# A change to a kernel

A Trainium2 kernel in raw Bass. Each change is traced through the code before it is run; then its result is given, and at the end why.

## The inputs

From the reference program:

~~~python
kernel_name = 'mk_macaron_d1_jaxref_r8_f296b4'
~~~

The reference program's inputs, by name, type and shape:

~~~text
L0_attn_x: float32 [4, 512, 128]
L0_attn_wq: float32 [128, 16, 64]
L0_attn_bq: float32 [16, 64]
L0_attn_wk: float32 [128, 16, 64]
L0_attn_bk: float32 [16, 64]
L0_attn_wv: float32 [128, 16, 64]
L0_attn_bv: float32 [16, 64]
L0_attn_wo: float32 [16, 64, 128]
L0_attn_bo: float32 [128]
L0_ffn_gate_w: float32 [128, 8]
L0_ffn_gate_b: float32 [8]
L0_ffn_w1: float32 [8, 128, 512]
L0_ffn_b1: float32 [8, 512]
L0_ffn_w2: float32 [8, 512, 128]
L0_ffn_b2: float32 [8, 128]
L0_ffn_ln_g: float32 [128]
L0_ffn_ln_b: float32 [128]
~~~

## The kernel

This version passes the check below. Parts that the changes do not touch are left out, as marked.

~~~python
from contextlib import ExitStack
import concourse.bass as bass
from concourse import mybir
ALU = mybir.AluOpType
ACT = mybir.ActivationFunctionType
F32 = mybir.dt.float32
F32R = mybir.dt.float32r
AX_X = mybir.AxisListType.X
P = 128
TILES = 16
TB = 8
BLK = TB * P
BANK = 512
E = 8
HC = 4
HP = 8
NB = 4
ST = 4
WU = 11
TEMP = 0.9
# ... lines 21 to 98 stand in the diff
    steps = timeline()
    place, ring_use, uses, kinds = {}, {}, {"A": 0, "C": 0}, {}
    feature_use = {}
    for st in steps:
        k = st[0]
# ... lines 104 to 110 stand in the diff
        if k in ("K", "Q"):
            feature_use[st] = len(feature_use)
    assert set(place) == set(steps) and len(place) == len(steps)
    at = {st: i for i, st in enumerate(steps)}
    c_uses_before_attention = sum(1 for st, (r, _) in ring_use.items() if r == "C" and at[st] < at[("attention",)])
    ctx = ExitStack()
    with ctx:
        def sb(name, shape, dt=F32, scope=ctx):
            return scope.enter_context(nc.sbuf_tensor(name, shape, dt))
        def sem(name):
            return ctx.enter_context(nc.semaphore(name))
        x = sb("x", [P, TILES, P])
        xh = sb("xh", [P, 2, BLK], F32R)
        xl = sb("xl", [P, 2, BLK], F32R)
        Wh = sb("Wh", [P, E, 2, BANK], F32R)
        Wl = sb("Wl", [P, E, 2, BANK], F32R)
        Ah = sb("Ah", [P, 3, 2 * BANK], F32R)
# ... lines 128 to 133 stand in the diff
        ksum = sb("ksum", [P, HP * 16])
        tok = sb("tok", [P, TB, P])
        ident = sb("ident", [P, P])
        pick = sb("pick", [48, HP, P], F32R)
# ... lines 138 to 144 left out
        gb = sb("gb", [P, E])
# ... lines 146 to 151 left out
        gL = sb("gL", [P, TB, E])
        gA = sb("gA", [P, TB, E])
        gB = sb("gB", [P, TB, E])
        gS = sb("gS", [P, TB, E])
        gX = sb("gX", [P, TB, E])
        gm1 = sb("gm1", [P, TB])
        gm2 = sb("gm2", [P, TB])
        gsum = sb("gsum", [P, TB])
        probs = sb("probs", [P, E, TB])
# ... lines 161 to 171 stand in the diff
        R = sb("R", [P, 2, 2 * BANK])
        X = sb("X", [P, 2, 2 * BANK])
        km = sb("km", [P, 2, 2 * BANK])
        qm = sb("qm", [P, HP, BANK])
        z2 = sb("z2", [48, BANK], F32R)
        oT = acc[:, 0, 0:BANK]
        zr = oT[0:16, :]
        psA = ctx.enter_context(nc.psum_tensor("psA", [P, 2, 2 * BANK], F32))
        psB = ctx.enter_context(nc.psum_tensor("psB", [P, 2, BANK], F32))
        psC = ctx.enter_context(nc.psum_tensor("psC", [P, 2, BANK], F32))
        table = nc.dram_tensor("gate_table", [4, E * TB, P], F32, kind="Internal").ap()
        def ps(st):
            ring, n = ring_use[st]
            return psA[:, n % 2, :] if ring == "A" else psC[:, :, :].rearrange("p a n -> p (a n)")
# ... lines 186 to 192 left out
        att_loaded = sem("att_loaded")
# ... lines 194 to 198 left out
        hi_split = sem("hi_split")
        w_ready = sem("w_ready")
        gw_ready = sem("gw_ready")
        cols_ready = sem("cols_ready")
        full = {"A": sem("fullA"), "C": sem("fullC")}
        b_full = sem("b_full")
        b_free = sem("b_free")
        stats_ready = sem("stats_ready")
        rstd_ready = sem("rstd_ready")
        tok_ready = sem("tok_ready")
# ... lines 209 to 214 stand in the diff
        pT_ready = sem("pT_ready")
        hid_ready = sem("hid_ready")
        hl_ready = sem("hl_ready")
        down_done = sem("down_done")
# ... lines 219 to 222 left out
        R_ready = sem("R_ready")
        X_ready = sem("X_ready")
        feature_ready = sem("feature_ready")
        v_ready = sem("v_ready")
        kv_done = sem("kv_done")
        kvd_ready = sem("kvd_ready")
        kvT_ready = sem("kvT_ready")
        G_ready = sem("G_ready")
        den_full = sem("den_full")
        den_read = sem("den_read")
        z_ready = sem("z_ready")
        qz_ready = sem("qz_ready")
        out_done = sem("out_done")
        oT_ready = sem("oT_ready")
        dve_chain = sem("dve_chain")
        pool_chain = sem("pool_chain")
        def wait_full(eng, st):
            ring, n = ring_use[st]
            eng.wait_ge(full[ring], n + 1)
        def wait_left(eng, st):
            kind, a = st[0], st[1:]
# ... lines 244 to 250 stand in the diff
                "K": (R_ready, place[st] + 1),
                "V": (v_ready, place[st] + 1),
                "Q": (X_ready, feature_use.get(st, 0) + 1),
                "kvT": (kvT_ready, place[st] + 1),
                "G": (G_ready, place[st] + 1),
                "z": (qz_ready, place[st] + 1),
                "oT": (x_ready, x_writes.get(st, 0)),
            }[kind]
            eng.wait_ge(done, n)
        def wait_free(eng, st):
            ring, n = ring_use[st]
            slots = 2 if ring == "A" else 1
            if n >= slots:
                wait_left(eng, used_by[ring, n - slots])
        def expert_no(r, b, e):
            return (2 * (r == FFN2) + b) * E + e
        def blocks_before(r, b):
# ... lines 268 to 273 stand in the diff
                x_writes[st] = len(x_writes) + 1
        tok_writes = {}
        for st in steps:
            if st[0] == "norm":
                tok_writes[st] = sum(k[0] == "norm" for k in tok_writes) + 1
        used_by = {v: st for st, v in ring_use.items()}
        last_c = used_by["C", c_uses_before_attention - 1]
        block = ctx.enter_context(nc.Block())
        @block.sync
        def _(sp):
# ... lines 284 to 287 left out
            sp.dma_start(x[:, 0:TB, :], x_v[:, 0:TB, :]).then_inc(x_loaded[0], 16)
            sp.dma_start(gw[:, :], gate_w).then_inc(small_loaded, 16)
            sp.dma_start(gb[:, :], gate_b.partition_broadcast(P)).then_inc(small_loaded, 16)
            sp.dma_start(rows[0:32, :], b1.rearrange("e (c k) -> (e c) k", k=P)).then_inc(rows_loaded, 16)
            sp.dma_start(rows[32:40, :], b2).then_inc(rows_loaded, 16)
            sp.dma_start(rows[40:48, :], bq.rearrange("(c j) m -> c (j m)", j=2)).then_inc(rows_loaded, 16)
            sp.dma_start(rows[48:49, :], bo.rearrange("(a d) -> a d", a=1)).then_inc(rows_loaded, 16)
            for st in steps:
                kind, a = st[0], st[1:]
                if kind == "W":
                    u, = a
                    if u >= 2:
                        sp.wait_ge(w_ready, u - 1)
                    s = stage[:, u % 2, :, :]
                    if u < E:
                        sp.dma_start(s[:, 0, :], w1[u]).then_inc(stage_loaded[u % 2], 16)
                        sp.dma_start(s[:, 1, :].rearrange("k (c d) -> k c d", c=HC), w2_v[u]).then_inc(stage_loaded[u % 2], 16)
                    else:
                        sp.dma_start(s.rearrange("p a n -> p (a n)"), att_w[u - E]).then_inc(stage_loaded[u % 2], 32)
                    if u == 1:
                        sp.dma_start(x[:, TB:TILES, :], x_v[:, TB:TILES, :]).then_inc(x_loaded[1], 16)
                        sp.dma_start(gain[:, :], ln_g.partition_broadcast(P)).then_inc(ln_loaded, 16)
# ... lines 310 to 317 stand in the diff
                    sp.dma_start(table[n], pT[:, :]).then_inc(table_stored, 16)
                elif kind == "down" and a[2] % HC == 0:
                    r, b, s = a
                    e = s // HC
                    g = expert_no(r, b, e)
                    sp.wait_ge(table_stored, 16 * (blocks_before(r, b) + 1))
                    if g >= 2:
                        sp.wait_ge(b_free, 2 * (g - 1))
# ... lines 326 to 332 stand in the diff
                    sp.dma_start(out_v[:, b * TB:(b + 1) * TB, :], x[:, b * TB:(b + 1) * TB, :]).then_inc(stored, 16)
            sp.wait_ge(stored, 32)
        @block.tensor
        def _(pe):
            def split3(o, ah, al, bh, bl, start, stop):
                nc.tensor.matmul(o, ah, bh, start=start, stop=False)
                nc.tensor.matmul(o, ah, bl, start=False, stop=False)
                return nc.tensor.matmul(o, al, bh, start=False, stop=stop)
            for st in steps:
                kind, a = st[0], st[1:]
                if st in ring_use:
                    wait_free(pe, st)
                if kind == "bias":
                    pe.wait_ge(rows_loaded, 64)
                    pe.wait_ge(consts_ready, 1)
                    nc.tensor.transpose(ps(st)[:, 0:49], rows[:, :], ident[0:49, 0:49]).then_inc(full["C"], 1)
                elif kind == "xT":
# ... lines 350 to 364 stand in the diff
                        th = xh[:, b, t * P:(t + 1) * P]
                        tl = xl[:, b, t * P:(t + 1) * P]
                        nc.tensor.matmul(o, th, gwh[:, :], start=True, stop=False)
# ... lines 368 to 383 stand in the diff
                    wl = Wl[:, e, 0, c * P:(c + 1) * P]
                    for j in range(2):
                        cs = slice(j * BANK, (j + 1) * BANK)
                        last = split3(ps(st)[:, cs], wh, wl, xh[:, b, cs], xl[:, b, cs], True, True)
                    last.then_inc(full["A"], 1)
                elif kind == "down":
                    r, b, s = a
                    e, c = divmod(s, HC)
                    g = expert_no(r, b, e)
                    k = blocks_before(r, b) * E * HC + s
                    pe.wait_ge(hl_ready, k + 1)
                    if r == FFN2 and b == 0 and s == 0:
                        pe.wait_ge(kvd_ready, NB)
                    wh = Wh[:, e, 1, c * P:(c + 1) * P]
                    wl = Wl[:, e, 1, c * P:(c + 1) * P]
                    for j in range(2):
# ... lines 400 to 406 stand in the diff
                elif kind == "accT":
                    r, b, ring = a
                    pe.wait_ge(acc_added, (blocks_before(r, b) + 1) * E)
                    for t in range(TB):
                        last = nc.tensor.transpose(ps(st)[:, t * P:(t + 1) * P], acc[:, b, t * P:(t + 1) * P], ident[:, :])
                    last.then_inc(full[ring], 1)
                elif kind in ("K", "V"):
# ... lines 414 to 420 stand in the diff
                    for j in range(2):
                        cs = slice(j * BANK, (j + 1) * BANK)
                        last = split3(ps(st)[:, cs], xh[:, n // 2, ts_], xl[:, n // 2, ts_], Ah[:, u, cs], Al[:, u, cs], True, True)
                    last.then_inc(full["A"], 1)
                elif kind == "Q":
                    n, j = a
                    cs = slice((n % 2) * BANK, (n % 2 + 1) * BANK)
                    for q in range(2):
                        c = 2 * j + q
                        last = split3(ps(st)[:, q * BANK:(q + 1) * BANK], Ah[:, 0, c * P:(c + 1) * P], Al[:, 0, c * P:(c + 1) * P],
                                      xh[:, n // 2, cs], xl[:, n // 2, cs], True, True)
                    last.then_inc(full["A"], 1)
                elif kind == "kv":
                    n, i = a
                    ti = ST * n + i
                    pe.wait_ge(feature_ready, feature_use[("K", n, i)] + 1)
# ... lines 437 to 440 left out
                    if i == 0 and n > 0:
                        pe.wait_ge(kvd_ready, n)
# ... lines 443 to 446 left out
                elif kind == "kvT":
                    n, = a
                    pe.wait_ge(kvd_ready, n + 1)
                    for c in range(HP):
                        last = nc.tensor.transpose(ps(st)[:, c * P:(c + 1) * P], kvd[:, c, :], ident[:, :])
                    last.then_inc(full["A"], 1)
                elif kind == "G":
                    n, = a
                    pe.wait_ge(kvT_ready, n + 1)
                    pe.wait_ge(att_loaded, 48)
                    for c in range(HP):
                        last = nc.tensor.matmul(ps(st)[:, c * P:(c + 1) * P], kvTs[:, c, :], wo_sb[:, c, :], start=True, stop=True)
                    last.then_inc(full["A"], 1)
                elif kind == "den":
                    n, = a
                    pe.wait_ge(kvd_ready, n + 1)
                    pe.wait_ge(feature_ready, feature_use[("Q", n, 3)] + 1)
                    if n > 0:
                        pe.wait_ge(oT_ready, n)
# ... lines 466 to 468 left out
                    last.then_inc(den_full, 1)
                elif kind == "z":
                    n, j = a
                    pe.wait_ge(z_ready, n + 1)
                    for q in range(2):
                        c = 2 * j + q
                        last = nc.tensor.matmul(ps(st)[:, q * BANK:(q + 1) * BANK], pick[:, c, :], z2[:, :], start=True, stop=True)
                    last.then_inc(full["A"], 1)
                elif kind == "out":
                    n, j = a
                    pe.wait_ge(qz_ready, HP // 2 * n + j + 1)
                    pe.wait_ge(G_ready, n + 1)
                    if j == 0:
# ... lines 482 to 489 stand in the diff
                    for t in range(ST):
                        last = nc.tensor.transpose(ps(st)[:, t * P:(t + 1) * P], oT[:, t * P:(t + 1) * P], ident[:, :])
                    last.then_inc(full["A"], 1)
        @block.scalar
# ... lines 494 to 500 stand in the diff
                    wait_full(act, st)
                    nc.scalar.copy(cols[:, :], ps(st)[:, 0:49]).then_inc(cols_ready, 1)
                elif kind == "xT":
# ... lines 504 to 512 stand in the diff
                    nc.scalar.activation(gX[:, :, :], gB[:, :, :], ACT.Exp, scale=1.0 / TEMP).then_inc(exp_ready, 1)
                elif kind == "up":
                    r, b, s = a
                    k = blocks_before(r, b) * E * HC + s
                    if k == 0:
# ... lines 518 to 528 stand in the diff
                    wait_full(act, st)
                    earlier = [s2 for s2 in steps[:at[st]] if s2[0] == "xT"]
                    act.wait_ge(full[ring_use[earlier[-1]][0]], ring_use[earlier[-1]][1] + 1)
                    if place[st]:
                        act.wait_ge(x_ready, x_writes[[s2 for s2 in steps[:at[st]] if s2[0] == "addin"][-1]])
                    nc.scalar.copy(tok[:, :, :].rearrange("p t d -> p (t d)"), ps(st)).then_inc(acc_in_tok, 1)
                elif kind == "attention":
                    act.wait_ge(down_done, 2 * E * HC)
                    act.wait_ge(hl_ready, 2 * E * HC)
                    act.wait_ge(acc_added, 2 * E)
                    act.wait_ge(w_ready, WU)
                elif kind == "K":
# ... lines 541 to 543 left out
                    if k >= 2:
                        act.wait_ge(feature_ready, k - 1)
                    nc.scalar.activation(X[:, k % 2, :], R[:, k % 2, :], ACT.Exp)
                    nc.scalar.activation(R[:, k % 2, :], R[:, k % 2, :], ACT.Relu).then_inc(X_ready, 1)
                elif kind == "Q":
# ... lines 549 to 551 left out
                    act.wait_ge(feature_ready, k - 1)
                    for q in range(2):
                        cs = slice(q * BANK, (q + 1) * BANK)
                        bias = cols[:, 40 + 2 * j + q:41 + 2 * j + q]
# ... lines 556 to 558 left out
                elif kind == "kvout":
# ... lines 560 to 562 left out
                    if n > 0:
                        act.wait_ge(den_full, n)
                    for hf in range(2):
                        ps_ = slice(64 * hf, 64 * hf + 64)
                        B3 = psB[ps_, :, 0:3 * (P + 1)].rearrange("p a (c m) -> p a c m", c=3)
                        C2 = psC[ps_, 0, 0:2 * (P + 1)].rearrange("p (c m) -> p c m", c=2)
                        cs = slice(64 * hf, 64 * hf + 64)
                        nc.scalar.copy(kvd[ps_, 0:6, cs].rearrange("p (a c) m -> p a c m", a=2), B3[:, :, :, cs])
                        nc.scalar.copy(kvd[ps_, 6:8, cs], C2[:, :, cs])
                        nc.scalar.copy(ksum[ps_, hf:hf + 91:18].rearrange("p (a c) -> p a c", a=2), B3[:, :, :, P])
                        last = nc.scalar.copy(ksum[ps_, 108 + hf:108 + hf + 19:18], C2[:, :, P])
                    last.then_inc(kvd_ready, 1)
                elif kind == "kvT":
                    n, = a
                    wait_full(act, st)
                    nc.scalar.copy(kvTs[:, :, :].rearrange("p c m -> p (c m)"), ps(st)).then_inc(kvT_ready, 1)
                elif kind == "G":
# ... lines 580 to 595 stand in the diff
            link_count = [0]
            def link(ins):
                link_count[0] += 1
                ins.then_inc(dve_chain, 1)
                dve.wait_ge(dve_chain, link_count[0])
            def block_stats(src):
                for t in range(TB):
                    last = nc.vector.bn_stats(bst[:, t, :], src(t))
                link(last)
# ... lines 605 to 607 left out
            def bc(v):
                return v.unsqueeze(2).to_broadcast([P, TB, E])
            for st in steps:
                kind, a = st[0], st[1:]
                if kind == "W" and a[0] == 0:
                    dve.wait_ge(small_loaded, 32)
                    link(nc.vector.tensor_copy(gwh[:, :], gw[:, :]))
                    nc.vector.tensor_tensor(gwl[:, :], gw[:, :], gwh[:, :].bitcast(F32), ALU.subtract).then_inc(gw_ready, 2)
                elif kind == "stats":
                    r, b = a
                    if r == FFN1:
                        dve.wait_ge(x_loaded[b], 16)
# ... lines 620 to 629 stand in the diff
                    earlier = [s2 for s2 in steps[:at[st]] if s2[0] == "xT"]
                    if earlier:
                        dve.wait_ge(full[ring_use[earlier[-1]][0]], ring_use[earlier[-1]][1] + 1)
                    for t in range(TB):
                        last = nc.vector.tensor_scalar(tok[:, t, :], x[:, b * TB + t, :], mv[:, t, 0:1], rstd[:, t:t + 1],
                                                       ALU.subtract, ALU.mult)
                    last.then_inc(tok_ready, 1)
                elif kind == "xT":
                    r, b, ring = a
# ... lines 639 to 662 stand in the diff
                    link(nc.vector.tensor_reduce(gsum[:, :], gA[:, :, :], AX_X, ALU.add))
                    link(nc.vector.reciprocal(gsum[:, :], gsum[:, :]))
                    nc.vector.tensor_tensor(probs[:, :, :].rearrange("p e t -> p t e"), gA[:, :, :], bc(gsum[:, :]),
                                            ALU.mult).then_inc(probs_ready, 1)
                elif kind == "probsT":
                    wait_full(dve, st)
                    if place[st]:
                        dve.wait_ge(table_stored, 16 * place[st])
                    nc.vector.tensor_copy(pT[:, :], ps(st)[0:E * TB, 0:P]).then_inc(pT_ready, 1)
                elif kind == "up":
# ... lines 673 to 681 stand in the diff
                    e = s // HC
                    g = expert_no(r, b, e)
                    k = blocks_before(r, b) * E * HC + s
                    dve.wait_ge(pb_loaded[g % 2], 16 * (g // 2 + 1))
                    if e == 0 and (r, b) != (FFN1, 0) and (r, b) != (FFN1, 1):
                        pr = ("accT", FFN1, b, "A" if b else "C")
                        dve.wait_ge(full[pr[3]], ring_use[pr][1] + 1)
                    if g >= 2:
                        dve.wait_ge(acc_added, g - 1)
                    for j in range(2):
                        cs = slice(j * BANK, (j + 1) * BANK)
                        if j == 0:
                            dve.wait_ge(b_full, g + 1)
                        else:
                            dve.wait_ge(down_done, k + 1)
# ... lines 697 to 700 left out
                elif kind == "accT":
                    r, b, ring = a
                    dve.wait_ge(acc_in_tok, place[st] + 1)
                    block_stats(lambda t: tok[:, t, :])
                elif kind == "addin":
                    r, b = a
                    me = [s2 for s2 in steps if s2[0] == "accT" and s2[1:3] == (r, b)][0]
                    dve.wait_ge(rstd_ready, 1 + sum(s2[0] in ("accT", "stats") for s2 in steps[:at[me]]))
# ... lines 709 to 712 left out
                    link(nc.vector.tensor_tensor(tok[:, :, :], tok[:, :, :], gain[:, :].unsqueeze(1).to_broadcast([P, TB, P]),
                                                 ALU.mult))
                    xb = x[:, b * TB:(b + 1) * TB, :]
                    dve.wait_ge(x_shifted, blocks_before(r, b) + 1)
                    nc.vector.tensor_tensor(xb, xb, tok[:, :, :], ALU.add).then_inc(x_ready, 1)
                elif kind == "attention":
                    dve.wait_ge(down_done, 2 * E * HC)
                    dve.wait_ge(acc_added, 2 * E)
                    dve.wait_ge(w_ready, WU)
                    dve.wait_ge(att_loaded, 48)
                    link(nc.vector.memset(z2[:, :].bitcast(F32), 0.0))
                elif kind == "K":
# ... lines 725 to 730 stand in the diff
                    ti = ST * n + i
                    wait_full(dve, st)
                    if ti >= 2:
                        dve.wait_ge(kv_done, ti - 1)
                    nc.vector.tensor_tensor(vt[:, ti % 2, :, 0:P], ps(st).rearrange("p (c m) -> p c m", c=HP),
                                            bkv[:, 1, :].rearrange("p (c m) -> p c m", c=HP), ALU.add).then_inc(v_ready, 1)
                elif kind in ("Kf", "Qf"):
# ... lines 738 to 740 left out
                    if kind == "Kf":
                        ti = ST * n + i
                        if ti >= 2:
                            dve.wait_ge(kv_done, ti - 1)
# ... lines 745 to 766 stand in the diff
                    q2 = qm[:, 2 * j:2 * j + 2, :].rearrange("p c n -> p (c n)")
                    nc.vector.tensor_tensor(q2, q2, ps(st), ALU.mult).then_inc(qz_ready, 1)
                elif kind == "oT":
                    n, = a
                    wait_full(dve, st)
                    xb = x[:, ST * n:ST * (n + 1), :]
# ... lines 773 to 779 stand in the diff
            def link(ins):
                link_count[0] += 1
                ins.then_inc(pool_chain, 1)
                pool.wait_ge(pool_chain, link_count[0])
            link(nc.gpsimd.memset(ident[:, :], 0.0))
            link(nc.gpsimd.affine_select(out=ident[:, :], in_=ident[:, :], compare_op=ALU.not_equal, fill=1.0, base=0,
                                         pattern=[[-1, P]], channel_multiplier=1))
            nc.gpsimd.memset(half[:, :], -0.5)
            link(nc.gpsimd.memset(hid[0:48, 0, :], 0.0))
            for row in (0, 32):
                v = hid[0:48, 0, :].rearrange("k (c j m) -> k c j m", c=HP, j=2)
# ... lines 791 to 798 left out
            for st in steps:
# ... lines 800 to 809 left out
                if kind == "W" and a[0] > 0:
# ... lines 811 to 816 left out
                    if u == 1:
                        pool.wait_ge(w_ready, 1)
                    nc.gpsimd.tensor_tensor(l, s, h.bitcast(F32), ALU.subtract).then_inc(w_ready, 1)
# ... lines 820 to 825 left out
                elif kind == "down" and a[2] % HC == HC - 1:
# ... lines 827 to 834 left out
                    else:
                        nc.gpsimd.tensor_tensor(acc[:, b, :], acc[:, b, :], gated[:, g % 2, :], ALU.add).then_inc(acc_added, 1)
# ... lines 837 to 840 left out
def kernel(**inputs):
# ... lines 842 to 847 left out
    for name in _INS:
        a = _np.ascontiguousarray(inputs[name])
        arrays[f"in_{name}_dram"] = a
        args.append(nc.dram_tensor(f"in_{name}_dram", a.shape, _mybir.dt.from_np(a.dtype), kind="ExternalInput").ap())
    for i, (shape, dtype) in enumerate(_OUTS):
        dt = _mybir.dt.from_np(_np.dtype(dtype))
        args.append(nc.dram_tensor(f"out_{i}_dram", shape, dt, kind="ExternalOutput").ap())
# ... lines 855 to 858 left out
~~~

## The check

Each version is built for the chip and then run in the instruction-level simulator with its race detector on. The run must end, and the outputs must be finite and agree with the reference within bounds. A version can fail by a data race, a semaphore race, a deadlock, NaN or inf, wrong values, a read of memory that it has not written, or a refusal by the build. The simulator fills memory that was never written with NaN and refuses most reads of bytes that still belong to an earlier tile. The race detector takes semaphore waits and drains, with what follows from them, as order. Queue order serves between TensorE's matmuls and transposes, except in the row-tile case below; on another engine it does not order a compute instruction's write after an earlier compute instruction's read, whatever the distance. It also counts as data races, when nothing orders them, two engines on one PSUM bank and 32-partition quadrant, reads included; two matmuls from different row tiles of one tiling mode into one bank and quadrant; and two Pool instructions in which different Q7 cores both read or both write the same 16 partitions, the cores being counted from each operand's start partition. A wait on an engine's compute instruction covers its earlier compute instructions. Most reads of SBUF or PSUM bytes last written under another tensor's name are refused, padding included.

## Change 1, to the kernel above

~~~diff
--- before.py
+++ after.py
@@ -21,78 +21,107 @@
 LN_EPS = 1e-5
 ATT_EPS = 1e-6
 FAR = -3.0e38
+LAG = 2
+HS = LAG + 1
 FFN1, ATT, FFN2 = 0, 1, 2
 def timeline():
     t = []
-    def norm(r, b):
-        t.extend([("stats", r, b), ("norm", r, b)])
-    def gate(r, b):
-        t.extend([("gate", r, b), ("probs", r, b), ("probsT", r, b)])
-    def ffn(r, b, between):
-        for s in range(E * HC):
+    unfinished = []
+    def feature(*st):
+        t.append(st)
+        if st[0] == "K":
+            t.append(("V", *st[1:]))
+        finish()
+        unfinished.append(("Kf" if st[0] == "K" else "Qf", *st[1:]))
+    def finish():
+        while unfinished:
+            t.append(unfinished.pop())
+    def rank(r, b, first, last):
+        t.extend(("rank", r, b, i) for i in range(first, last))
+    def ffn(r, first, between):
+        for k in range(first, 2 * E * HC):
+            b, s = divmod(k, E * HC)
             t.append(("up", r, b, s))
-            t.extend(between.get(s, ()))
-            if s > 0:
-                t.append(("down", r, b, s - 1))
-            elif b == 1:
-                t.append(("down", r, 0, E * HC - 1))
-    def kv_steps(n, i):
-        t.extend([("K", n, i), ("V", n, i), ("Kf", n, i)])
-        if i:
-            t.append(("kv", n, i - 1))
-    def head(n):
-        kv_steps(n, 0)
-        kv_steps(n, 1)
-    def middle(n):
-        kv_steps(n, 2)
-        kv_steps(n, 3)
-        t.extend([("Q", n, 0), ("kv", n, 3), ("kvout", n), ("Q", n, 1), ("Qf", n, 0), ("Q", n, 2), ("Qf", n, 1),
-                  ("kvT", n), ("Q", n, 3), ("Qf", n, 2), ("Qf", n, 3), ("G", n), ("den", n)])
-    def tail(n):
-        t.extend([("z", n, 0), ("z", n, 1), ("out", n, 0), ("z", n, 2), ("out", n, 1), ("z", n, 3),
-                  ("out", n, 2), ("out", n, 3), ("outc", n)])
-    t += [("W", 0), ("W", 1)]
-    t += [("stats", FFN1, 0), ("bias",), ("norm", FFN1, 0), ("xT", FFN1, 0, "C"), ("gate", FFN1, 0), ("probs", FFN1, 0)]
-    between = {4 * e: [("W", e + 2)] for e in range(E)}
-    between[0] += [("probsT", FFN1, 0)]
-    between[24] += [("W", 10)]
-    between[5] = [("stats", FFN1, 1)]
-    between[6] = [("norm", FFN1, 1), ("xT", FFN1, 1, "C")]
-    between[9] = [("gate", FFN1, 1)]
-    between[10] = [("probs", FFN1, 1)]
-    between[11] = [("probsT", FFN1, 1)]
+            t.extend(between.get((b, s), ()))
+            if k >= LAG:
+                t.append(("down", r, *divmod(k - LAG, E * HC)))
+        t.extend(("down", r, *divmod(k, E * HC)) for k in range(2 * E * HC - LAG, 2 * E * HC))
+    t += [("W", 0), ("stats", FFN1, 0), ("bias",), ("norm", FFN1, 0), ("W0",), ("W", 1), ("xT", FFN1, 0, "C"),
+          ("gate", FFN1, 0, "C")]
+    rank(FFN1, 0, 0, 2)
+    between = {(0, HC * e): [("W", e + 2)] for e in range(E)}
+    between[0, 0] += [("rank", FFN1, 0, 2), ("rank", FFN1, 0, 3), ("probs", FFN1, 0)]
+    between[0, 1] = [("probsT", FFN1, 0, "C")]
+    between[0, 30] = [("W", 10)]
+    between[0, 6] = [("stats", FFN1, 1)]
+    between[0, 7] = [("norm", FFN1, 1)]
+    between[0, 9] = [("xT", FFN1, 1, "C")]
+    between[0, 10] = [("gate", FFN1, 1, "C")]
+    for i in range(4):
+        between.setdefault((0, 12 + i), []).append(("rank", FFN1, 1, i))
+    between[0, 17] = [("probs", FFN1, 1)]
+    between[0, 18] = [("probsT", FFN1, 1, "C")]
+    between[1, 2] = [("kvbias",)]
+    between[1, 4] = [("accT", FFN1, 0, "C")]
+    between[1, 7] = [("addin", FFN1, 0)]
+    between[1, 10] = [("stats", ATT, 0)]
+    between[1, 12] = [("norm", ATT, 0)]
+    between[1, 14] = [("xT", ATT, 0, "C")]
     ffn(FFN1, 0, between)
-    ffn(FFN1, 1, {4: [("accT", FFN1, 0, "C")], 6: [("addin", FFN1, 0)], 8: [("stats", ATT, 0)],
-                  10: [("norm", ATT, 0), ("xT", ATT, 0, "C")]})
-    t.append(("down", FFN1, 1, E * HC - 1))
     t.append(("attention",))
-    head(0)
-    t += [("accT", FFN1, 1, "A")]
-    middle(0)
+    feature("K", 0, 0)
+    feature("K", 0, 1)
+    feature("Q", 0, 0)
+    t += [("kv", 0, 0), ("accT", FFN1, 1, "A")]
+    feature("K", 0, 2)
+    feature("Q", 0, 1)
+    t += [("kv", 0, 1)]
+    feature("K", 0, 3)
     t += [("addin", FFN1, 1)]
-    head(1)
-    t += [("denz", 0)]
-    tail(0)
-    t += [("stats", ATT, 1), ("norm", ATT, 1)]
-    middle(1)
-    t += [("oT", 0), ("xT", ATT, 1, "A")]
-    head(2)
-    t += [("denz", 1)]
-    tail(1)
-    middle(2)
-    t += [("oT", 1), ("stats", FFN2, 0)]
-    head(3)
-    t += [("denz", 2), ("norm", FFN2, 0)]
-    tail(2)
-    t += [("xT", FFN2, 0, "A")]
-    middle(3)
-    t += [("oT", 2), ("denz", 3)]
-    tail(3)
-    t += [("oT", 3), ("ffn2",), ("gate", FFN2, 0), ("probs", FFN2, 0)]
-    ffn(FFN2, 0, {0: [("probsT", FFN2, 0)], 2: [("stats", FFN2, 1)], 4: [("norm", FFN2, 1), ("xT", FFN2, 1, "C")],
-                  7: [("gate", FFN2, 1)], 8: [("probs", FFN2, 1)], 9: [("probsT", FFN2, 1)]})
-    ffn(FFN2, 1, {4: [("accT", FFN2, 0, "C")], 6: [("addin", FFN2, 0)]})
-    t += [("down", FFN2, 1, E * HC - 1), ("accT", FFN2, 1, "C"), ("addin", FFN2, 1)]
+    feature("Q", 0, 2)
+    t += [("kv", 0, 2)]
+    feature("Q", 0, 3)
+    t += [("kv", 0, 3), ("kvout", 0)]
+    for n in range(NB - 1):
+        m = n + 1
+        feature("K", m, 0)
+        t += [("kvT", n), ("den", n), ("denz", n, 0)]
+        feature("K", m, 1)
+        t += [("kv", m, 0), ("denz", n, 1), ("G", n)]
+        feature("K", m, 2)
+        t += [("kv", m, 1), ("z", n, 0), ("z", n, 1), ("out", n, 0)]
+        feature("Q", m, 0)
+        t += [("z", n, 2), ("out", n, 1)]
+        feature("Q", m, 1)
+        t += [("z", n, 3), ("out", n, 2)]
+        feature("K", m, 3)
+        feature("Q", m, 2)
+        t += [("out", n, 3), ("outc", n), ("kv", m, 2)]
+        if n == 0:
+            t += [("stats", ATT, 1)]
+        feature("Q", m, 3)
+        if n == 0:
+            t += [("norm", ATT, 1), ("xT", ATT, 1, "A")]
+        if n == 2:
+            t += [("xT", FFN2, 0, "A")]
+        t += [("oT", n), ("kv", m, 3), ("kvout", m)]
+        if n == 1:
+            t += [("stats", FFN2, 0), ("norm", FFN2, 0)]
+    n = NB - 1
+    finish()
+    t += [("gate", FFN2, 0, "A"), ("kvT", n), ("den", n), ("denz", n, 0), ("denz", n, 1), ("G", n)]
+    rank(FFN2, 0, 0, 2)
+    t += [("z", n, 0), ("z", n, 1), ("out", n, 0)]
+    rank(FFN2, 0, 2, 4)
+    t += [("z", n, 2), ("out", n, 1), ("probs", FFN2, 0), ("z", n, 3), ("out", n, 2), ("probsT", FFN2, 0, "A"), ("out", n, 3),
+          ("outc", n), ("oT", n), ("ffn2",)]
+    between = {(0, 2): [("stats", FFN2, 1)], (0, 4): [("norm", FFN2, 1)], (0, 6): [("xT", FFN2, 1, "C")],
+               (0, 7): [("gate", FFN2, 1, "C")], (0, 14): [("probs", FFN2, 1)], (0, 15): [("probsT", FFN2, 1, "C")],
+               (1, 4): [("accT", FFN2, 0, "C")], (1, 7): [("addin", FFN2, 0)]}
+    for i in range(4):
+        between[0, 10 + i] = [("rank", FFN2, 1, i)]
+    ffn(FFN2, 0, between)
+    t += [("accT", FFN2, 1, "C"), ("addin", FFN2, 1)]
     return t
 def kernel_body(nc: bass.Bass, x_in, wq, bq, wk, bk, wv, bv, wo, bo, gate_w, gate_b,
                         w1, b1, w2, b2, ln_g, ln_b, out):
@@ -104,7 +133,7 @@
         place[st] = kinds.get(k, 0)
         kinds[k] = place[st] + 1
         ring = st[-1] if st[-1] in ("A", "C") else (
-            "A" if k in ("up", "K", "V", "Q", "kvT", "G", "z", "oT") else "C" if k in ("bias", "gate", "probsT") else None)
+            "A" if k in ("up", "K", "V", "Q", "kvT", "G", "z", "oT") else "C" if k == "bias" else None)
         if ring:
             ring_use[st] = (ring, uses[ring])
             uses[ring] += 1
@@ -128,6 +157,7 @@
         Al = sb("Al", [P, 3, 2 * BANK], F32R)
         wo_sb = sb("wo_sb", [P, HP, P])
         bkv = sb("bkv", [P, 2, 2 * BANK])
+        stage = bkv[:, :, :].rearrange("p s (a n) -> p s a n", a=2)
         acc = sb("acc", [P, 2, BLK])
         vt = sb("vt", [P, 2, HP, P + 1])
         kvd = sb("kvd", [P, HP, P])
@@ -161,11 +191,10 @@
         pT = sb("pT", [E * TB, P])
         ffn_only = ExitStack()
         pb = sb("pb", [P, 2, BLK], scope=ffn_only)
+        hh = sb("hh", [P, HS, BLK], F32R, scope=ffn_only)
         hid = sb("hid", [P, 2, BLK], scope=ffn_only)
-        hh = sb("hh", [P, 2, BLK], F32R, scope=ffn_only)
-        hl = sb("hl", [P, 2, BLK], F32R, scope=ffn_only)
+        hl = sb("hl", [P, HS, BLK], F32R, scope=ffn_only)
         gated = sb("gated", [P, 2, BLK], scope=ffn_only)
-        stage = sb("stage", [P, 2, 2, BANK], scope=ffn_only)
         ffn_only.close()
         kvTs = sb("kvTs", [P, HP, P])
         Gs = sb("Gs", [P, HP, P])
@@ -209,6 +238,7 @@
         x_shifted = sem("x_shifted")
         xh_ready = sem("xh_ready")
         xT_ready = sem("xT_ready")
+        logits_read = sem("logits_read")
         logits_ready = sem("logits_ready")
         exp_ready = sem("exp_ready")
         probs_ready = sem("probs_ready")
@@ -244,7 +274,7 @@
             done, n = {
                 "bias": (cols_ready, 1),
                 "xT": (xT_ready, place[st] + 1),
-                "gate": (logits_ready, place[st] + 1),
+                "gate": (logits_read, place[st] + 1),
                 "probsT": (pT_ready, place[st] + 1),
                 "up": (hid_ready, place[st] + 1),
                 "accT": (acc_in_tok, place[st] + 1),
@@ -268,6 +298,10 @@
             return 2 * (r == FFN2) + b
         def x_parts(r, b):
             return {FFN1: None, ATT: ("addin", FFN1, b), FFN2: ("oT", 2 * b + 1)}[r]
+        def xT_place(r, b):
+            return place[next(st for st in place if st[:3] == ("xT", r, b))]
+        def last_use(*kinds_blocks):
+            return max(n for st, (ring, n) in ring_use.items() if ring == "A" and any(st[:len(k)] == k for k in kinds_blocks)) + 1
         x_writes = {}
         for st in steps:
             if st[0] in ("addin", "oT"):
@@ -310,8 +344,10 @@
                         sp.dma_start(shift[:, :], ln_b.partition_broadcast(P)).then_inc(ln_loaded, 16)
                     if u == 8:
                         sp.dma_start(wo_sb[:, :, :], wo.rearrange("(c j) m d -> (j m) c d", j=2)).then_inc(att_loaded, 16)
-                        sp.dma_start(bkv[:, 0, :], bk.rearrange("h m -> (h m)").partition_broadcast(P)).then_inc(att_loaded, 16)
-                        sp.dma_start(bkv[:, 1, :], bv.rearrange("h m -> (h m)").partition_broadcast(P)).then_inc(att_loaded, 16)
+                elif kind == "kvbias":
+                    sp.wait_ge(w_ready, WU)
+                    sp.dma_start(bkv[:, 0, :], bk.rearrange("h m -> (h m)").partition_broadcast(P)).then_inc(att_loaded, 16)
+                    sp.dma_start(bkv[:, 1, :], bv.rearrange("h m -> (h m)").partition_broadcast(P)).then_inc(att_loaded, 16)
                 elif kind == "probsT":
                     n = place[st]
                     sp.wait_ge(pT_ready, n + 1)
@@ -326,7 +362,7 @@
                     row = table[blocks_before(r, b), e * TB:(e + 1) * TB, :].rearrange("t p -> (t p)")
                     sp.dma_start(pb[:, g % 2, :], row.partition_broadcast(P)).then_inc(pb_loaded[g % 2], 16)
                 elif kind == "ffn2":
-                    sp.wait_ge(out_done, NB)
+                    sp.wait_ge(out_done, NB * HP // 2)
                 elif kind == "addin" and a[0] == FFN2:
                     b = a[1]
                     sp.wait_ge(x_ready, x_writes[st])
@@ -350,15 +386,15 @@
                     r, b, ring = a
                     pe.wait_ge(tok_ready, tok_writes[("norm", r, b)])
                     pe.wait_ge(consts_ready, 1)
+                    if r == FFN2 and b == 1:
+                        pe.wait_ge(kvd_ready, NB)
+                        pe.wait_ge(oT_ready, NB)
                     for t in range(TB):
                         last = nc.tensor.transpose(ps(st)[:, t * P:(t + 1) * P], tok[:, t, :], ident[:, :])
                     last.then_inc(full[ring], 1)
                 elif kind == "gate":
-                    r, b = a
-                    if r == FFN2 and b == 0:
-                        pe.wait_ge(kvd_ready, NB)
-                        pe.wait_ge(oT_ready, NB)
-                    pe.wait_ge(xT_ready, place[("xT", r, b, "A" if ("xT", r, b, "A") in place else "C")] + 1)
+                    r, b, ring = a
+                    pe.wait_ge(xT_ready, xT_place(r, b) + 1)
                     pe.wait_ge(gw_ready, 2)
                     for t in range(TB):
                         o = ps(st)[:, t * E:(t + 1) * E]
@@ -368,16 +404,16 @@
                         nc.tensor.matmul(o, th, gwl[:, :], start=False, stop=False)
                         nc.tensor.matmul(o, tl, gwh[:, :], start=False, stop=False)
                         last = nc.tensor.matmul(o, tl, gwl[:, :], start=False, stop=True)
-                    last.then_inc(full["C"], 1)
+                    last.then_inc(full[ring], 1)
                 elif kind == "probsT":
                     pe.wait_ge(probs_ready, place[st] + 1)
                     nc.tensor.transpose(ps(st)[0:E * TB, 0:P], probs[:, :, :].rearrange("p e t -> p (e t)"),
-                                        ident[:, :]).then_inc(full["C"], 1)
+                                        ident[:, :]).then_inc(full[a[2]], 1)
                 elif kind == "up":
                     r, b, s = a
                     e, c = divmod(s, HC)
                     if s == 0:
-                        pe.wait_ge(xT_ready, place[("xT", r, b, "A" if ("xT", r, b, "A") in place else "C")] + 1)
+                        pe.wait_ge(xT_ready, xT_place(r, b) + 1)
                     if r == FFN1 and b == 0 and c == 0:
                         pe.wait_ge(w_ready, e + 1)
                     wh = Wh[:, e, 0, c * P:(c + 1) * P]
@@ -400,7 +436,7 @@
                         cs = slice(j * BANK, (j + 1) * BANK)
                         if c == 0 and g > 0:
                             pe.wait_ge(b_free, 2 * (g - 1) + j + 1)
-                        last = split3(psB[:, j, :], wh, wl, hh[:, k % 2, cs], hl[:, k % 2, cs], c == 0, c == HC - 1)
+                        last = split3(psB[:, j, :], wh, wl, hh[:, k % HS, cs], hl[:, k % HS, cs], c == 0, c == HC - 1)
                         if c == HC - 1 and j == 0:
                             last.then_inc(b_full, 1)
                     last.then_inc(down_done, 1)
@@ -414,7 +450,7 @@
                     n, i = a
                     if kind == "K" and i == 0 and n % 2 == 0:
                         b = n // 2
-                        pe.wait_ge(xT_ready, place[("xT", ATT, b, "A" if b else "C")] + 1)
+                        pe.wait_ge(xT_ready, xT_place(ATT, b) + 1)
                         pe.wait_ge(w_ready, WU)
                     ts_ = slice((ST * (n % 2) + i) * P, (ST * (n % 2) + i + 1) * P)
                     u = 1 if kind == "K" else 2
@@ -482,8 +518,7 @@
                         pe.wait_ge(den_read, n + 1)
                     for c in (2 * j, 2 * j + 1):
                         last = nc.tensor.matmul(psC[:, 1, :], Gs[:, c, :], qm[:, c, :], start=(c == 0), stop=(c == HP - 1))
-                    if j == 3:
-                        last.then_inc(out_done, 1)
+                    last.then_inc(out_done, 1)
                 elif kind == "oT":
                     n, = a
                     pe.wait_ge(oT_ready, n + 1)
@@ -494,7 +529,7 @@
         def _(act):
             for st in steps:
                 kind, a = st[0], st[1:]
-                if kind == "W" and a[0] == 0:
+                if kind == "W0":
                     act.wait_ge(stage_loaded[0], 32)
                     nc.scalar.copy(Wh[:, 0, :, :], stage[:, 0, :, :]).then_inc(hi_split, 1)
                 elif kind == "bias":
@@ -504,9 +539,10 @@
                     r, b, ring = a
                     wait_full(act, st)
                     if r == ATT:
-                        act.wait_ge(down_done, (b + 1) * E * HC)
+                        act.wait_ge(full["A"], last_use(("up", FFN1, b)))
                     if r == FFN2:
-                        act.wait_ge(full["A"], ring_use[("Q", 2 * b + 1, 3)][1] + 1)
+                        m = 2 * b + 1
+                        act.wait_ge(full["A"], last_use(("K", m), ("V", m), ("Q", m)))
                     nc.scalar.copy(xh[:, b, :], ps(st)).then_inc(xh_ready, 1)
                 elif kind == "probs":
                     act.wait_ge(logits_ready, place[st] + 1)
@@ -518,11 +554,12 @@
                         act.wait_ge(cols_ready, 1)
                         act.wait_ge(consts_ready, 1)
                     wait_full(act, st)
+                    if k >= HS:
+                        act.wait_ge(down_done, k - HS + 1)
                     if k >= 2:
-                        act.wait_ge(down_done, k - 1)
                         act.wait_ge(hl_ready, k - 1)
                     bias = cols[:, s:s + 1]
-                    nc.scalar.activation(hh[:, k % 2, :], ps(st), ACT.Gelu, bias=bias)
+                    nc.scalar.activation(hh[:, k % HS, :], ps(st), ACT.Gelu, bias=bias)
                     nc.scalar.activation(hid[:, k % 2, :], ps(st), ACT.Gelu, bias=bias).then_inc(hid_ready, 1)
                 elif kind == "accT":
                     r, b, ring = a
@@ -580,16 +617,16 @@
                     n, = a
                     wait_full(act, st)
                     if n > 0:
-                        act.wait_ge(out_done, n)
+                        act.wait_ge(out_done, HP // 2 * n)
                     nc.scalar.copy(Gs[:, :, :].rearrange("p c m -> p (c m)"), ps(st)).then_inc(G_ready, 1)
                 elif kind == "outc":
                     n, = a
-                    act.wait_ge(out_done, n + 1)
+                    act.wait_ge(out_done, HP // 2 * (n + 1))
                     if n > 0:
                         act.wait_ge(full["A"], ring_use[("oT", n - 1)][1] + 1)
                     nc.scalar.activation(oT[:, :], psC[:, 1, :], ACT.Identity, bias=cols[:, 48:49]).then_inc(oT_ready, 1)
                 elif kind == "ffn2":
-                    act.wait_ge(out_done, NB)
+                    act.wait_ge(out_done, NB * HP // 2)
                     act.wait_ge(full["A"], ring_use[("oT", NB - 1)][1] + 1)
         @block.vector
         def _(dve):
@@ -620,10 +657,10 @@
                     else:
                         dve.wait_ge(x_ready, x_writes[x_parts(r, b)])
                     block_stats(lambda t: x[:, b * TB + t, :])
-                    if r == FFN1 and b == 0:
-                        dve.wait_ge(hi_split, 1)
-                        nc.vector.tensor_tensor(Wl[:, 0, :, :], stage[:, 0, :, :], Wh[:, 0, :, :].bitcast(F32),
-                                                ALU.subtract).then_inc(w_ready, 1)
+                elif kind == "W0":
+                    dve.wait_ge(hi_split, 1)
+                    nc.vector.tensor_tensor(Wl[:, 0, :, :], stage[:, 0, :, :], Wh[:, 0, :, :].bitcast(F32),
+                                            ALU.subtract).then_inc(w_ready, 1)
                 elif kind == "norm":
                     r, b = a
                     dve.wait_ge(rstd_ready, place[("stats", r, b)] + 1 + sum(s2[0] == "accT" for s2 in steps[:at[("stats", r, b)]]))
@@ -639,24 +676,27 @@
                     dve.wait_ge(xh_ready, place[st] + 1)
                     nc.vector.tensor_tensor(xl[:, b, :], ps(st), xh[:, b, :].bitcast(F32), ALU.subtract).then_inc(xT_ready, 1)
                 elif kind == "gate":
-                    r, b = a
                     wait_full(dve, st)
-                    link(nc.vector.tensor_tensor(gL[:, :, :], ps(st)[:, 0:TB * E].rearrange("p (t e) -> p t e", t=TB),
-                                                 gb[:, :].unsqueeze(1).to_broadcast([P, TB, E]), ALU.add))
+                    nc.vector.tensor_tensor(gL[:, :, :], ps(st)[:, 0:TB * E].rearrange("p (t e) -> p t e", t=TB),
+                                            gb[:, :].unsqueeze(1).to_broadcast([P, TB, E]), ALU.add).then_inc(logits_read, 1)
+                    dve.wait_ge(logits_read, place[st] + 1)
+                    link(nc.vector.tensor_reduce(gm1[:, :], gL[:, :, :], AX_X, ALU.max))
+                elif kind == "rank":
+                    i = a[2]
                     rank = order[:, :].unsqueeze(1).to_broadcast([P, TB, E])
-                    link(nc.vector.tensor_reduce(gm1[:, :], gL[:, :, :], AX_X, ALU.max))
-                    link(nc.vector.tensor_tensor(gA[:, :, :], gL[:, :, :], bc(gm1[:, :]), ALU.is_equal))
-                    link(nc.vector.tensor_tensor(gA[:, :, :], gA[:, :, :], rank, ALU.mult))
-                    link(nc.vector.tensor_reduce(gm2[:, :], gA[:, :, :], AX_X, ALU.max))
-                    link(nc.vector.tensor_tensor(gS[:, :, :], gA[:, :, :], bc(gm2[:, :]), ALU.is_equal))
-                    link(nc.vector.scalar_tensor_tensor(gA[:, :, :], gS[:, :, :], FAR, gL[:, :, :], ALU.mult, ALU.add))
-                    link(nc.vector.tensor_reduce(gm2[:, :], gA[:, :, :], AX_X, ALU.max))
-                    link(nc.vector.tensor_tensor(gA[:, :, :], gA[:, :, :], bc(gm2[:, :]), ALU.is_equal))
-                    link(nc.vector.tensor_tensor(gA[:, :, :], gA[:, :, :], rank, ALU.mult))
-                    link(nc.vector.tensor_reduce(gm2[:, :], gA[:, :, :], AX_X, ALU.max))
-                    link(nc.vector.tensor_tensor(gA[:, :, :], gA[:, :, :], bc(gm2[:, :]), ALU.is_equal))
-                    link(nc.vector.tensor_tensor(gS[:, :, :], gS[:, :, :], gA[:, :, :], ALU.add))
-                    nc.vector.tensor_tensor(gB[:, :, :], gL[:, :, :], bc(gm1[:, :]), ALU.subtract).then_inc(logits_ready, 1)
+                    best = gm1 if i == 0 else gm2
+                    if i in (0, 2):
+                        link(nc.vector.tensor_tensor(gA[:, :, :], gL[:, :, :] if i == 0 else gX[:, :, :], bc(best[:, :]), ALU.is_equal))
+                        link(nc.vector.tensor_tensor(gA[:, :, :], gA[:, :, :], rank, ALU.mult))
+                        link(nc.vector.tensor_reduce(gm2[:, :], gA[:, :, :], AX_X, ALU.max))
+                    elif i == 1:
+                        link(nc.vector.tensor_tensor(gS[:, :, :], gA[:, :, :], bc(gm2[:, :]), ALU.is_equal))
+                        link(nc.vector.scalar_tensor_tensor(gX[:, :, :], gS[:, :, :], FAR, gL[:, :, :], ALU.mult, ALU.add))
+                        link(nc.vector.tensor_reduce(gm2[:, :], gX[:, :, :], AX_X, ALU.max))
+                    else:
+                        link(nc.vector.tensor_tensor(gA[:, :, :], gA[:, :, :], bc(gm2[:, :]), ALU.is_equal))
+                        link(nc.vector.tensor_tensor(gS[:, :, :], gS[:, :, :], gA[:, :, :], ALU.add))
+                        nc.vector.tensor_tensor(gB[:, :, :], gL[:, :, :], bc(gm1[:, :]), ALU.subtract).then_inc(logits_ready, 1)
                 elif kind == "probs":
                     dve.wait_ge(exp_ready, place[st] + 1)
                     link(nc.vector.tensor_tensor(gA[:, :, :], gX[:, :, :], gS[:, :, :], ALU.mult))
@@ -673,9 +713,9 @@
                     r, b, s = a
                     k = blocks_before(r, b) * E * HC + s
                     dve.wait_ge(hid_ready, k + 1)
-                    if k >= 2:
-                        dve.wait_ge(down_done, k - 1)
-                    nc.vector.tensor_tensor(hl[:, k % 2, :], hid[:, k % 2, :], hh[:, k % 2, :].bitcast(F32),
+                    if k >= HS:
+                        dve.wait_ge(down_done, k - HS + 1)
+                    nc.vector.tensor_tensor(hl[:, k % HS, :], hid[:, k % 2, :], hh[:, k % HS, :].bitcast(F32),
                                             ALU.subtract).then_inc(hl_ready, 1)
                 elif kind == "down" and a[2] % HC == HC - 1:
                     r, b, s = a
@@ -725,6 +765,8 @@
                     n, i = a
                     k = feature_use[st]
                     wait_full(dve, st)
+                    if k >= 2:
+                        dve.wait_ge(feature_ready, k - 1)
                     nc.vector.tensor_tensor(R[:, k % 2, :], ps(st), bkv[:, 0, :], ALU.add).then_inc(R_ready, 1)
                 elif kind == "V":
                     n, i = a
@@ -745,22 +787,26 @@
                         dst = km[:, ti % 2, :]
                     else:
                         if n > 0:
-                            dve.wait_ge(out_done, n)
+                            dve.wait_ge(out_done, HP // 2 * (n - 1) + i + 1)
                         dst = qm[:, 2 * i:2 * i + 2, :].rearrange("p c n -> p (c n)")
                     nc.vector.scalar_tensor_tensor(dst, X[:, k % 2, :], 1.0, R[:, k % 2, :], ALU.min, ALU.add)\
                         .then_inc(feature_ready, 1)
                 elif kind == "denz":
-                    n, = a
-                    dve.wait_ge(den_full, n + 1)
-                    if n > 0:
-                        dve.wait_ge(full["A"], ring_use[("oT", n - 1)][1] + 1)
-                    nc.vector.tensor_scalar(zr[:, :], psC[0:16, 1, :], ATT_EPS, None, ALU.add).then_inc(den_read, 1)
-                    dve.wait_ge(den_read, n + 1)
-                    link(nc.vector.reciprocal(zr[:, :], zr[:, :]))
-                    if n > 0:
+                    n, hf = a
+                    if hf == 0:
+                        dve.wait_ge(den_full, n + 1)
+                        if n > 0:
+                            dve.wait_ge(full["A"], ring_use[("oT", n - 1)][1] + 1)
+                        nc.vector.tensor_scalar(zr[:, :], psC[0:16, 1, :], ATT_EPS, None, ALU.add).then_inc(den_read, 1)
+                        dve.wait_ge(den_read, n + 1)
+                    cs = slice(hf * BANK // 2, (hf + 1) * BANK // 2)
+                    link(nc.vector.reciprocal(zr[:, cs], zr[:, cs]))
+                    if hf == 0 and n > 0:
                         dve.wait_ge(full["A"], ring_use[("z", n - 1, 3)][1] + 1)
-                    link(nc.vector.tensor_copy(z2[0:16, :], zr[:, :]))
-                    nc.vector.tensor_tensor(z2[32:48, :], zr[:, :], z2[0:16, :].bitcast(F32), ALU.subtract).then_inc(z_ready, 1)
+                    link(nc.vector.tensor_copy(z2[0:16, cs], zr[:, cs]))
+                    last = nc.vector.tensor_tensor(z2[32:48, cs], zr[:, cs], z2[0:16, cs].bitcast(F32), ALU.subtract)
+                    if hf == 1:
+                        last.then_inc(z_ready, 1)
                 elif kind == "z":
                     n, j = a
                     wait_full(dve, st)
@@ -773,7 +819,7 @@
                     nc.vector.tensor_tensor(xb, xb, ps(st)[:, 0:BANK].rearrange("p (t d) -> p t d", t=ST),
                                             ALU.add).then_inc(x_ready, 1)
                 elif kind == "ffn2":
-                    dve.wait_ge(out_done, NB)
+                    dve.wait_ge(out_done, NB * HP // 2)
         @block.gpsimd
         def _(pool):
             link_count = [0]
~~~

### Trace

1. The diff, in order.
- `timeline` is rewritten: downs lag ups by `LAG = 2`, gate work splits into `rank` steps, and `W0`, `kvbias` and half `denz` steps appear.
- Ring choice: gate and probsT carry their ring.
- `stage` becomes a view of `bkv`.
- hh and hl get `HS = 3` slots.
- `logits_read` is new, and gate is freed by it.
- `xT_place` and `last_use` are new.
- The bkv loads move to `kvbias`.
- `out_done` counts per j, 16 in all.
- The psC guards move from gate to xT FFN2 1.
- ACT and DVE waits for xT, up, K, Qf and denz change.

2. Space. The FFN scope was six 8 KiB tensors, 48 KiB. Now it is pb 8, hh 12, hid 8, hl 12, gated 8, again 48 KiB. Growth is zero.

3. Does the bias load overwrite weights still in stage? `kvbias` runs `sp.wait_ge(w_ready, WU)`. DVE gives 1 at W0 and Pool gives one for each of u = 1..10, so 11 means every split has been done. Pool's u = 1 waits for `w_ready` 1, so the increments are ordered. DVE's read follows `hi_split`. W10 sits at (0,30) and kvbias at (1,2), so nothing later is needed. `att_loaded` is 16+32 = 48, as waited. Stage bytes are read under the name bkv, which also wrote them.

4. Startup deadlock? Pool at ("W",1) waits for DVE's W0, which follows norm 0, which needs the stats. All of these precede ("W",1) in the list. Every engine walks one list, so waits on earlier steps alone cannot close a cycle.

5. hh with three slots. k=0,1,2 use slots 0,1,2. At k=3 ACT waits `down_done` 1, which is down 0, issued at up 2. At k=33 it waits 31, down 30, issued at up 32. At k=64 it waits 62, all within FFN1. DVE's hl uses the same counts. ACT also waits `hl_ready` k-1, so hid slot k%2 and the old hh slot have been read. The PE reads `hh[:, k % HS]` after `hl_ready` k+1. At the end, downs 62 and 63 are emitted after the loop, before attention's `down_done` 64.

6. Does accT FFN1 0 at (1,4) precede its last down? Down (0,31) comes at k=33, which is (1,1). It precedes.

7. Aliases. The attention tensors lie over the FFN scope: kvTs/Gs over pb, R over hh, X over hh and hid, km over hid and hl, qm over hl and gated. ACT and DVE at attention wait `down_done` 64 and `acc_added` 16, with `hl_ready` 64 on ACT. Back in FFN2, SP, ACT and DVE wait `out_done` 16, after all kv, G and out reads. Closed both ways.

8. The split gate. DVE writes gL, increments `logits_read`, waits on it, then links gm1. Rank 0: gA, gA*rank, gm2. Rank 1: gS, masked logits in gX, gm2. Rank 2 reads gX. Rank 3 finishes gS and gB and signals `logits_ready`. Can ACT's Exp overwrite gX early? It waits `logits_ready`, behind every gX read. The next block's rank 1 write follows the linked `gX*gS` product. The arithmetic is the old one with gX for the masked copy.

9. Feature order. `feature` emits K (and V), then the previous Kf/Qf, so `feature_ready` keeps the order of `feature_use`. DVE's new wait at K, k=2, is `feature_ready` 1: Kf00 was emitted in the feature before. kv(0,0) comes after K00, K01, Kf00, Q00, Kf01. In iteration n, kv(m,0) follows Kf(m,0), kv(m,1) follows Kf(m,1), and kv(m,2), kv(m,3) follow theirs. V(0,2) needs kv00, V(0,3) needs kv01, V(m,3) needs kv(m,1), V(m,0) needs kv(n,2); all are earlier.

10. qm reuse by quarters. Qf(m,i) waits `out_done` 4n+i+1. Qf(1,0) wants 1, and out(0,0) precedes it. Qf(1,1) wants 2 and follows out(0,1); Qf(1,2) wants 3 and follows out(0,2); Qf(1,3) wants 4 and falls in the next feature, after out(0,3). The last, Qf(3,3) at `finish()`, wants 12, and out(2,3) is earlier. Could den(n), which reads all of qm, still be running? It precedes out(n,0) on the PE, whose completion covers it.

11. denz halves. hf=0 writes all of zr from psC bank 1 after `den_full`, and waits `den_read` on its own queue. Each half links reciprocal and copy; columns 0:256 and 256:512 are disjoint. `z_ready` rises only at hf=1, covering the earlier half, and z waits n+1. z2 reuse waits for z(n-1,3) at hf=0, ahead of both copies. zr lies in oT, and outc follows out, hence z, hence `z_ready`.

12. kvd and ksum. kvout(m) waits `den_full` m before it rewrites them. kvT(n) also reads kvd, but it stands before den(n) on the PE, so den's completion covers it. kv(m,0) restarts psB and psC bank 0 only after `kvd_ready`. Gs is rewritten after `out_done` 4n.

13. PSUM. psC bank 1 runs den, denz, out, outc; out waits `den_read` and the next den waits `oT_ready`. kv uses bank 0. Gate and probsT of FFN2 0 now use psA slots, which are separate banks, freed by `logits_read` 3 and `pT_ready` 3. The moved `kvd_ready`/`oT_ready` waits sit before xT FFN2 1, the first ring-C use after attention. The Trainium skill's PSUM page makes two engines on one bank and quadrant a collision even for reads; each pair here has a semaphore chain.

14. xh overwrites. xT ATT b waits the last up of FFN1 b; xT FFN2 b waits the last K, V or Q of n=2b+1. K(0..1) and Q(0..1) read half 0, n=2,3 half 1, so the counts fit. K(2,0) waits xT ATT 1, placed one iteration earlier.

15. tok and stats. norm ATT 1 follows `x_ready` of addin FFN1 1, the last tok reader on DVE. norm FFN2 0 follows xT ATT 1's full count. No stats step comes between a stats and its norm. The pool code for rstd and x_shifted is left out and unchanged; it follows the same list.

16. Weighing: no printed line leaves an access open. The riskiest new access is the bias DMA over the staged weights, closed by `sp.wait_ge(w_ready, WU)`, followed by Qf's early write of qm, closed by the per-j `out_done`. The remaining doubt is in the left-out lines. The forecast is a pass.

Verdict before the run: it passes the check (chance of passing: 86 in 100).

### Result

The version passed the check.

## Why change 1 passed

A near version failed with a data race:

~~~text
RaceCondition: Single-core race (core 0)
WRITE(R) without proper synchronization with prior op READ(R) which is DVE instruction #265, but this WRITE is only synchronized with DVE instructions through #263.
Prior Instruction I-4573 : DVE TensorScalarPtr wait:S[kv_done]>=1 out=[dt.float32@km_set:[[2048, 128], [1, 1024]]] in=[dt.float32@X_set+1024:[[2048, 128], [1, 1024]], 1, dt.float32@R_set+1024:[[2048, 128], [1, 1024]]] op0=AluOpType.min reverse0=False op1=AluOpType.add reverse1=False apply_transpose=False is_tensor_scalar_addr=False is_scalar_tensor_tensor=True is_tensor_tensor_scan=False negate_second_output=False  update:S[feature_ready]++1
[cut]
~~~

From that version to this one:

~~~diff
--- before.py
+++ after.py
@@ -766,4 +766,6 @@
                     k = feature_use[st]
                     wait_full(dve, st)
+                    if k >= 2:
+                        dve.wait_ge(feature_ready, k - 1)
                     nc.vector.tensor_tensor(R[:, k % 2, :], ps(st), bkv[:, 0, :], ALU.add).then_inc(R_ready, 1)
                 elif kind == "V":
~~~

The change reorders the features, and the tight place is the reuse of `R[:, k % 2, :]`. K(0,2) has k=3 and K(0,3) has k=5, so both use slot 1. Kf(0,2) reads that slot, and K(0,3)'s add is the next DVE write to it. DVE now waits `dve.wait_ge(feature_ready, k - 1)`, which is 4 and means that feature 3 has completed.

The near version lacks this wait. Its message fits: the prior read has `S[kv_done]>=1` (ti=2), `R_set+1024` (slot 1) and `km_set` at slot 0, so it is Kf(0,2). The write is likely K(0,3).

There, `wait_full` reaches DVE only through the psA ring. K(0,3) reuses the slot of V(0,2), whose `v_ready` comes before Qf(0,0) and Kf(0,2). That fits #263, then #265 as the reader.

Before the change, the order K, V, Kf made the same ring protect R. The PE waited on the previous K's `R_ready`, a DVE increment after the older Kf. The deciding rule comes from the check: outside TensorE, queue order does not order a compute instruction's write after an earlier compute instruction's read, and a semaphore wait does.

On a chip. No chip run of this version is shown, and a pass in the simulator leaves that open.

The trace in hindsight. Step 9 came nearest, naming the new wait and the feature order, but it never asked what the wait protects. The write of R after Kf's read went untested, and step 16 ranked the bias DMA and qm as riskiest.

Step 9 is false in "DVE's new wait at K, k=2, is `feature_ready` 1: Kf00". By `feature_use`, k=2 is Q(0,0). The first K with k >= 2 is K(0,2), k=3, which waits 2 and so covers Kf(0,1). K(0,3), k=5, waits 4.

The other steps' counts recompute correctly: `w_ready` 11, `down_done` 1, 31 and 62, and `out_done` 12 and 16. Step 15 rested partly on left-out Pool lines, and the pass settles that doubt for the check.

To carry over. When a reorder of steps changes which use preceded a PSUM ring slot, check each double-buffered SBUF tensor that one non-TensorE engine both reads and rewrites. The ring's semaphore may now stop short of the last read, so find a wait that covers it.
